# A change to a kernel

A Trainium2 kernel in raw Bass for eight cores. Each change is traced through the code before it is run; then its result is given, and at the end why.

## The inputs

From the reference program:

~~~python
kernel_name = 'mk_decoder_preln_d1_seqx_r8_8889a7'
~~~

The reference program's inputs, by name, type and shape, before any split over the cores:

~~~text
x: float32 [8, 256, 256]
ctx_2048: float32 [8, 1601, 256]
L0_attn_Wq: float32 [256, 2048]
L0_attn_Wk: float32 [256, 512]
L0_attn_Wv: float32 [256, 512]
L0_attn_Wo: float32 [2048, 256]
L0_xattn_q_w: float32 [256, 256]
L0_xattn_q_b: float32 [256]
L0_xattn_k_w: float32 [256, 256]
L0_xattn_k_b: float32 [256]
L0_xattn_v_w: float32 [256, 256]
L0_xattn_v_b: float32 [256]
L0_xattn_k_img_w: float32 [256, 256]
L0_xattn_k_img_b: float32 [256]
L0_xattn_v_img_w: float32 [256, 256]
L0_xattn_v_img_b: float32 [256]
L0_xattn_o_w: float32 [256, 256]
L0_xattn_o_b: float32 [256]
L0_xattn_norm_q_w: float32 [256]
L0_xattn_norm_k_w: float32 [256]
L0_xattn_norm_k_img_w: float32 [256]
L0_ffn_Wr: float32 [256, 8]
L0_ffn_Wg: float32 [8, 256, 256]
L0_ffn_Wu: float32 [8, 256, 256]
L0_ffn_Wd: float32 [8, 256, 256]
~~~

## The kernel

This version passes the check below. Parts that the changes do not touch are left out, as marked.

~~~python
import concourse.bass as bass
from concourse import mybir
from contextlib import ExitStack
F32 = mybir.dt.float32
BF16 = mybir.dt.bfloat16
F32R = mybir.dt.float32r
I32 = mybir.dt.int32
ALU = mybir.AluOpType
ACT = mybir.ActivationFunctionType
X_AXIS = mybir.AxisListType.X
P = 128
CORES, S, D = 8, 256, 256
NT = S // P
FT = D // P
LN_EPS, RMS_EPS = 1e-5, 1e-6
HQ, HKV, HD, WIN = 16, 4, 128, 64
NBLK = S // WIN
NSTEP = NBLK * 2
P_RING = 4
NH, XD = 16, 16
N_TXT, N_IMG = 1344, 257
NKEY = N_TXT + N_IMG
KT_TILES = -(-NKEY // P)
LAST = NKEY - (KT_TILES - 1) * P
MIX = N_TXT // P
HALF = N_TXT - MIX * P
NG = 4
HH = NH // 2
PHASES = [(0, 0), (1, 0), (0, 1), (1, 1)]
NPH = len(PHASES)
XSTEP = NPH * KT_TILES
PARTS = [(0, 0), (1, 0), (2, 0), (0, 1), (1, 1), (0, 2), (1, 2)]
QSLOT = [(0, 3), (3, 5), (5, 7)]
NPART = len(PARTS)
KROWS = XD * NPART
XROWS = KROWS + 2
MAXN = N_TXT // 3
MAX_CHUNKS = [(0, MAXN), (MAXN, MAXN), (2 * MAXN, MAXN), (N_TXT, N_IMG)]
NCHK = len(MAX_CHUNKS)
NO_SCORE = -3e38
XP_RING = 3
KW_RING = 3
CHUNKS = [(0, 2), (2, 4), (4, 6), (6, 8), (8, 10), (10, 11), (11, 13)]
NCH = len(CHUNKS)
NORM_BATCHES = [(0, 6), (6, 13)]
VW = XD + 1
E, F = 8, 256
W_RING = 4
W_RAW = 2
NEWTON = 3
def kinds_of(t):
    return [(0, 0, P)] if t < MIX else [(0, 0, HALF), (1, HALF, P)] if t == MIX else [(1, 0, key_count(t))]
def chunk_of(t):
    return next((j, t - t0) for j, (t0, t1) in enumerate(CHUNKS) if t0 <= t < t1)
def v_slots(t):
    return (t,) if t < MIX else (MIX, MIX + 1) if t == MIX else (t + 1,)
def key_count(t):
    return LAST if t == KT_TILES - 1 else P
def chunk_keys(j):
    return CHUNKS[j][0] * P, min(CHUNKS[j][1] * P, NKEY)
def key_kinds(j):
    k0, k1 = chunk_keys(j)
    return [(w, max(k0, a), min(k1, b)) for w, a, b in ((0, 0, N_TXT), (1, N_TXT, NKEY)) if max(k0, a) < min(k1, b)]
COPIED = [(0, 2, 3, 5, 6), (3,), (3,), (3,)]
COPIES = [(ph, h) for ph in range(NPH) for h in COPIED[ph]]
def maxima(ph):
    out, behind = [], []
    for h in range(HH):
        units = [("mx", ph, h, c) for c in range(NCHK)]
        out += units[:2] + behind + units[2:]
        behind = [("hm", ph, h)] if h in COPIED[ph] else []
    return out + behind
FRONT = [(("ak", 0), 0), (("ak", 1), 1), (("aq", 0), 1), (("aq", 1), 1), (("ak", 2), 1), (("ak", 3), 2), (("vt", 0), 1), (("vt", 1), 0),
         (("aq", 2), 1), (("aq", 3), 2), (("aq", 4), 1), (("kind",), 0), (("aq", 5), 1), (("aq", 6), 0), (("aq", 7), 0)]
class Context:
    def __init__(self):
        self.made, self.squared = 0, 0
        self.after = [(6, g) for g in ([("kr", 0)], [], [("sc", 0)], [("kt", 0), ("sc", 1), ("ks", 0)],
                                       [("kp", 0), ("kt", 1), ("sc", 2), ("ks", 1)], [("kp", 1), ("kt", 2), ("ks", 2)])]
        self.after += [(13, g) for g in ([("kr", 1), ("kp", 2)], [], [("sc", 3)], [("kt", 3), ("sc", 4)],
                                         [("ks", 3), ("kt", 4), ("sc", 5)], [("ks", 4), ("kt", 5), ("kp", 3), ("sc", 6)],
                                         [("ks", 5), ("kt", 6), ("kp", 4)], [("ks", 6), ("kp", 5)],
                                         [("kp", 6), ("krow", 0), ("kd", 0), ("kd", 1)])]
    def product(self):
        t = self.made
        self.made += 1
        j, i = chunk_of(t)
        last = t + 1 == CHUNKS[j][1]
        return [("kk", t)] + self.squares(t) + ([("ct", j + 2)] if last and j + 2 < NCH else [])
    def squares(self, until):
        out = [("sq", t) for t in range(self.squared, until)]
        self.squared = until
        return out
    def next(self):
        if not self.after or self.after[0][0] > self.made:
            return []
        need, group = self.after.pop(0)
        return (self.squares(need) if self.squared < need else []) + group
def schedule():
    context = Context()
    ev = [("ln",), ("ct", 0)] + context.product() + [("xt",), ("ct", 1)]
    for e, keys in FRONT:
        for _ in range(keys):
            ev += context.product()
        ev += [e] + context.next()
    early = maxima(0)
    values = [("vv", t) for t in range(KT_TILES)]
    def some(n):
        return [early.pop(0) for _ in range(min(n, len(early)))]
    behind = {3: [("o", 0, 0), ("o", 0, 1)], 4: [("o", 0, 2), ("o", 0, 3), ("x1", 0)], 5: [("xa", 0), ("xT", 0)], 6: [("q", 0), ("qsq", 0)],
# ... lines 111 to 123 left out
    ev += [("o", 1, 0), ("o", 1, 1), ("v", NSTEP - 1), ("qx", 0, 0), ("qx", 0, 1)]
    ev += [("o", 1, 2), ("qx", 0, 2), ("qx", 0, 3)] + some(8) + [("o", 1, 3)] + some(4) + [("x1", 1)]
    ev += some(5) + [("xa", 1)] + some(2) + [("xT", 1)] + some(2) + [("q", 1), ("qsq", 1)]
    ev += some(len(early)) + [("mred", 0), ("mpost", 0), ("qr", 1), ("wd", 0), ("wd", 1), ("wrd",), ("xb", 0), ("xb", 1), ("vb",)]
    mid = {s: [] for s in range(XSTEP)}
    end = {s: [] for s in range(XSTEP + 1)}
    for ph in range(1, NPH):
        s0, s1 = max(0, KT_TILES * (ph - 1) - 3), KT_TILES * ph - 3
        units = maxima(ph)
        for i, e in enumerate(units):
            at, part = divmod(i * (s1 - s0) * 3 // len(units), 3)
            (mid if part == 0 else end)[s0 + at].append(e)
        end[s1 - 1] += [("mred", ph)]
        end[s1] += [("mpost", ph)]
    for at, steps in ((2, [("qx", 1, 0), ("qx", 1, 1)]), (4, [("qx", 1, 2), ("qx", 1, 3)])):
        end[at] += steps
    for ph in range(NPH - 1):
        mid[KT_TILES * (ph + 1) + 2] += [("otr", ph)]
    for at, steps in ((30, [("atr", 0)]), (32, [("oproj", 0)]), (33, [("ln3", 0)]), (35, [("cT", 0)])):
        end[at] += steps
    for e, at in ((0, 14), (1, 24), (2, 32), (3, 40)):
        end[at] += [("ws", e), ("wd", e + W_RAW)]
    end[45] += [("wr",)]
# ... lines 147 to 150 left out
        if s and s % KT_TILES == 0:
            ev += [("oev", s // KT_TILES - 1)]
        ev += end[s]
    ev += [("pv", XSTEP - 1), ("oev", NPH - 1), ("otr", NPH - 1), ("atr", 1), ("oproj", 1), ("ln3", 1), ("cT", 1)]
    for e in range(E + 1):
        if e < E:
            ev += [("gu", e)]
# ... lines 158 to 166 left out
                ev += [("wd", e - 1 + W_RING + W_RAW)]
    return ev
SCHEDULE = schedule()
MISC1 = dict.fromkeys(("ct", "kk", "kt", "xT", "q", "qx", "mx", "mpost"), (6, 7))
MISC3 = dict.fromkeys(("mx", "mpost", "xT", "q", "qx", "otr", "atr", "oproj", "cT"), (4, 5, 7))
BANKS = [MISC1 | dict.fromkeys(("xt", "ak", "aq", "vt", "v", "vv"), (4, 5)) | {"s": (0, 1), "t": (2, 3)},
         MISC1 | {"v": (4,), "vv": (4,), "o": (5,), "s": (0, 1), "t": (2, 3), "mx": (0, 1, 2, 3)},
         MISC3 | {"st": (0, 2), "gu": (0, 2), "router": (7,), "dn": (4, 5)}]
O_BANK = 6
def bank_uses():
    used, turn, place, stretch, before = [0] * 8, {}, {}, 0, None
# ... lines 178 to 190 left out
PLACE, USED_BEFORE = bank_uses()
def decoder_layer(nc, a, out):
    ctx = ExitStack()
    with ctx:
        def sb(name, shape, dt=F32, stack=ctx):
            return stack.enter_context(nc.sbuf_tensor(name, shape, dt))
        def sem(name):
            return ctx.enter_context(nc.semaphore(name))
        X = sb("X", [P, NT, D])
        ident = sb("ident", [P, P])
# ... lines 201 to 212 left out
        Vc = sb("Vc", [P, KT_TILES + 1, NH, VW])
        ks01_wq = sb("ks01_wq", [P, 4 * NKEY])
        ks23_made = sb("ks23_made", [P, 4 * NKEY])
        KS = [m[:, :].bitcast(BF16).rearrange("p (g h n) -> p g h n", g=2, h=4) for m in (ks01_wq, ks23_made)]
# ... lines 217 to 219 left out
        QS = sb("QS", [P, NG, 4, S], BF16)
# ... lines 221 to 226 left out
        qparts = sb("qparts", [P, NT, NH, NPART, XD], BF16)
        sumsq_q = sb("sumsq_q", [P, NT])
        q_rstd = sb("q_rstd", [P, NT])
        xmax = sb("xmax", [P, NPH, HH, NCHK])
        mtop = sb("mtop", [P, 2, HH])
        mneg = sb("mneg", [P, 2 * HH])
        mT = sb("mT", [2 * HH, P], BF16)
        junk = sb("junk", [P, D])
        with ExitStack() as sa:
            XT = sb("XT", [P, FT, S], stack=sa)
# ... lines 237 to 242 left out
            XN = made[:, at[4] + 2 * D:at[4] + 2 * D + NT * D].rearrange("p (t n) -> p t n", t=NT)
# ... lines 244 to 248 left out
            VT = wv_vt[:, FT * HKV * HD:].rearrange("p (h n) -> p h n", h=HKV)
            kw = wv_vt[:, 0:KW_RING * FT * 2 * P].rearrange("p (r f n) -> p r f n", r=KW_RING, f=FT)
            wo = sb("wo", [P, HQ, D], stack=sa)
            QT = sb("QT", [P, NBLK, HQ, WIN], stack=sa)
            KT = sb("KT", [P, HKV, S], stack=sa)
            V = sb("V", [P, 3, HKV * HD], stack=sa)
            PA = sb("PA", [P, P_RING, 512], stack=sa)
            PT = sb("PT", [P, 2, 512], stack=sa)
            wk = PA[:, 0:2, :].rearrange("p r n -> p (r n)").rearrange("p (f n) -> p f n", f=FT)
            maskf = PT[:, 0, 0:3 * P].rearrange("p (m n) -> p m n", m=3)
            OT = sb("OT", [P, HQ, S], stack=sa)
# ... lines 260 to 269 left out
        with ExitStack() as sc:
            attnT = sb("attnT", [P, FT, S], stack=sc)
            XN3 = sb("XN3", [P, NT, D], stack=sc)
# ... lines 273 to 276 left out
            PX = sb("PX", [P, XP_RING, 2, 512], stack=sc)
            Osb = sb("Osb", [P, 2, S], stack=sc)
            copied = sb("copied", [P, 2, NCHK - 1, MAXN], BF16, stack=sc)
            attn = sb("attn", [P, NT, D], stack=sc)
            oinv = sb("oinv", [P, 2, 2, 4], stack=sc)
            otmp = sb("otmp", [P, 2, 2, 64], stack=sc)
# ... lines 283 to 295 left out
        psum = ctx.enter_context(nc.psum_tensor("psum", [P, 8, 512], F32))
# ... lines 297 to 312 left out
        kind_cast, kind_rows = sem("kind_cast"), [sem(f"kind_rows{i}") for i in range(2)]
# ... lines 314 to 321 left out
        copied_part, copied_max = sem("copied_part"), sem("copied_max")
        mneg_ready, m_rows = sem("mneg_ready"), sem("m_rows")
        pv_done, o_evac, attn_part = sem("pv_done"), sem("o_evac"), sem("attn_part")
# ... lines 325 to 327 left out
        c_xn, c_xhi, c_shift, c_exp = sem("c_xn"), sem("c_xhi"), sem("c_shift"), sem("c_exp")
# ... lines 329 to 331 left out
        def wait_full(eng, *e):
            b, n = PLACE[e]
            eng.wait_ge(bank_full[b], n + 1)
        def wait_read(eng, *e):
            b, n = PLACE[e]
            eng.wait_ge(bank_free[b], n + 1)
        def wait_all_read(eng, steps):
            last = {}
            for e in steps:
                b, n = PLACE[e]
                last[b] = max(last.get(b, 0), n + 1)
            for b, n in sorted(last.items()):
                eng.wait_ge(bank_free[b], n)
        def link_on(eng, semaphore):
            count = [0]
            def link(ins):
                count[0] += 1
                ins.then_inc(semaphore, 1)
                eng.wait_ge(semaphore, count[0])
            return link
        @block.sync
        def _(sp):
            def load_heads(w, n, h0, h1, done):
                sp.dma_start(w[:, :, h0 * HD:h1 * HD],
                             a[n][:, h0 * HD:h1 * HD].rearrange("(f p) n -> p f n", p=P)).then_inc(done, 16)
            def wt(name):
                return a[name].rearrange("(f p) n -> p f n", p=P)
            c_ = a["ctx"]
            def load_text(t0, t1, done):
                sp.dma_start(ctxk[:, t0:t1, :], c_[N_IMG + t0 * P:N_IMG + t1 * P, :].rearrange("(t p) d -> p t d", p=P)).then_inc(done, 16)
# ... lines 362 to 364 left out
            def load_keys(i, s):
                sp.dma_start(xk_w[i], wt(f"wT_k{s}")).then_inc(load_xk[i], 16)
                sp.dma_start(xk_b[i], a[f"L0_xattn_k{s}_b"].partition_broadcast(P)).then_inc(load_xk_b[i], 16)
# ... lines 368 to 397 left out
            for e in SCHEDULE:
                kind_, arg = e[0], e[1:]
                if kind_ == "krow":
# ... lines 401 to 406 left out
                    else:
                        wait_read(sp, "xt")
                        wait_all_read(sp, [("kk", t) for t in range(KT_TILES)])
                        wait_all_read(sp, [("vv", t) for t in range(KT_TILES)])
                    sp.dma_start(KS[half][KROWS:XROWS, :, :, :].rearrange("p g h n -> p (g h) n"),
                                 kind[:, :].unsqueeze(1).to_broadcast([2, NH // 2, NKEY])).then_inc(kind_rows[half], 16)
                elif kind_ == "kd":
                    g = arg[0]
                    half, r = divmod(g, 2)
                    for i, (pk, _) in enumerate(PARTS):
                        sp.dma_start(KS[half][XD * i:XD * (i + 1), r, :, :], kp[64 * r:64 * r + 64, pk, half, :]).then_inc(ks_loaded[g], 16)
                elif kind_ == "mpost":
                    wait_read(sp, *e)
                    half, qt = PHASES[arg[0]]
                    sp.dma_start(QS[KROWS:XROWS, 2 * half:2 * half + 2, :, qt * P:(qt + 1) * P].rearrange("p g h n -> p (g h) n"),
                                 mT[:, :]).then_inc(m_rows, 16)
                elif kind_ == "wrd":
                    sp.dma_start(wr[:, :, :], a["L0_ffn_Wr"].rearrange("(f p) n -> p f n", p=P)).then_inc(load_r, 16)
                    sp.dma_start(tri[:, :, :], a["c_tri"]).then_inc(load_r, 16)
# ... lines 426 to 439 left out
        def _(pe):
            def product(dst, stationary, moving, first, last):
                for k, (s_, m_) in enumerate(((0, 0), (0, 1), (1, 0))):
                    mm = pe.matmul(dst, stationary(s_), moving(m_), start=first and k == 0, stop=last and k == 2)
                return mm
            def project(dst, w, head):
                for f in range(FT):
                    mm = pe.matmul(dst, w[:, f, head * HD:(head + 1) * HD], XT[:, f, :], start=(f == 0), stop=(f == FT - 1))
                return mm
            pe.wait_ge(load_ident, 16)
            OBv = bank[O_BANK].rearrange("p (k q) -> p k q", k=2)
            for e in SCHEDULE:
# ... lines 452 to 578 left out
                                       identb[:, :], start=True, stop=True)
                    mm.then_inc(done, 1)
                elif kind_ == "mx":
                    ph, h, c = arg
                    half, qt = PHASES[ph]
                    g = 2 * half + h // 4
                    if (h % 4, c) == (0, 0):
                        pe.wait_ge(ks_loaded[g], 16 * NPART)
                        wait_read(pe, "qx", qt, g)
                    k0, kn = MAX_CHUNKS[c]
                    pe.matmul(dst[:, 0:kn], QS[0:KROWS, g, h % 4, qt * P:(qt + 1) * P], KS[half][0:KROWS, h // 4, h % 4, k0:k0 + kn],
                              start=True, stop=True).then_inc(done, 1)
                elif kind_ == "mpost":
                    pe.wait_ge(mneg_ready, arg[0] + 1)
                    pe.transpose(dst[0:2 * HH, 0:P], mneg[:, :], ident[:, :]).then_inc(done, 1)
                elif kind_ == "st":
                    s = arg[0]
                    ph, t = divmod(s, KT_TILES)
                    half, qt = PHASES[ph]
                    kn = key_count(t)
                    if s < 2:
                        pe.wait_ge(bank_free[b + 1], USED_BEFORE[b + 1])
                    if s == 0 or s == KT_TILES:
                        pe.wait_ge(kind_rows[half], 16)
                    if t == 0:
                        pe.wait_ge(m_rows, 16 * (ph + 1))
                    for h in range(HH):
                        mm = pe.matmul(psum[0:kn, b + h // 4, (h % 4) * P:(h % 4 + 1) * P], KS[half][0:XROWS, h // 4, h % 4, t * P:t * P + kn],
                                       QS[0:XROWS, 2 * half + h // 4, h % 4, qt * P:(qt + 1) * P], start=True, stop=True)
                    mm.then_inc(done, 1)
                elif kind_ == "pv":
                    s = arg[0]
                    ph, t = divmod(s, KT_TILES)
                    half = PHASES[ph][0]
                    kn = key_count(t)
                    if s == 0:
                        pe.wait_ge(bank_free[O_BANK], USED_BEFORE[O_BANK])
                        wait_all_read(pe, [("vv", k) for k in range(KT_TILES)])
                    if t == 0 and ph:
                        pe.wait_ge(o_evac, ph)
                    wait_read(pe, "st", s)
                    for v in v_slots(t):
                        for h in range(HH):
                            gg, r = divmod(h, 4)
                            mm = pe.matmul(OBv[32 * r:32 * r + VW, v // (MIX + 1), gg * P:(gg + 1) * P], Vc[0:kn, v, HH * half + h, :],
                                           PX[0:kn, s % XP_RING, gg, r * P:(r + 1) * P],
                                           start=(v == 0 and gg == 0), stop=(v == KT_TILES and gg == 1), skip_group_check=True,
                                           tile_position=(0, 32 * r))
                    mm.then_inc(pv_done, 1)
                elif kind_ == "otr":
                    pe.wait_ge(o_evac, arg[0] + 1)
                    for kd in range(2):
                        for gg in range(2):
                            o = (2 * kd + gg) * P
                            mm = pe.transpose(dst[:, o:o + P], Osb[:, kd, gg * P:(gg + 1) * P], ident[:, :])
                    mm.then_inc(done, 1)
                elif kind_ == "atr":
                    u = arg[0]
                    pe.wait_ge(attn_part, 2 * (u + 1))
                    for f in range(FT):
                        mm = pe.transpose(dst[:, f * P:(f + 1) * P], attn[:, u, f * P:(f + 1) * P], ident[:, :])
                    mm.then_inc(done, 1)
                elif kind_ == "oproj":
                    u = arg[0]
                    pe.wait_ge(load_xo, 32)
                    wait_read(pe, "atr", u)
                    for f in range(FT):
                        mm = pe.matmul(dst[:, 0:D], attnT[:, f, u * P:(u + 1) * P], xo_w[:, f, :], start=(f == 0), stop=(f == FT - 1))
                    mm.then_inc(done, 1)
                elif kind_ == "cT":
                    u = arg[0]
                    pe.wait_ge(c_xn, u + 1)
                    for f in range(FT):
                        mm = pe.transpose(dst[:, f * P:(f + 1) * P], XN3[:, u, f * P:(f + 1) * P], ident[:, :])
                    mm.then_inc(done, 1)
# ... lines 654 to 660 left out
                elif kind_ == "gu":
                    ex = arg[0]
                    if ex == 0:
                        wait_all_read(pe, [("cT", u) for u in range(NT)])
                    pe.wait_ge(w_lo, ex + 1)
                    for j in range(2):
# ... lines 667 to 680 left out
        def _(act):
            act.wait_ge(sums_cleared, 2)
            for e in SCHEDULE:
# ... lines 684 to 752 left out
                elif kind_ == "xT":
                    u = arg[0]
                    wait_full(act, *e)
                    act.activation(xT[:, :, u * P:(u + 1) * P], src[:, 0:D].rearrange("p (f n) -> p f n", f=FT), ACT.Copy).then_inc(done, 1)
                elif kind_ == "qsq":
                    u = arg[0]
                    wait_read(act, "q", u)
                    if u == 0:
                        act.wait_ge(sq_done, KT_TILES)
                    else:
                        act.wait_ge(qsq_done, u)
                    act.activation(junk[:, :], qraw[:, u, :], ACT.Square, accum_out=sumsq_q[:, u:u + 1]).then_inc(qsq_done, 1)
                elif kind_ == "qr":
                    u = arg[0]
                    for i, (s0, s1) in enumerate(QSLOT):
                        act.wait_ge(q_parts, 3 * u + i + 1)
                        act.activation(qparts[:, u, :, s0 + 1:s1, :],
                                       qparts[:, u, :, s0:s0 + 1, :].to_broadcast([P, NH, s1 - s0 - 1, XD]), ACT.Copy).then_inc(q_copied, 1)
                elif kind_ == "qx":
                    u, g = arg
                    wait_full(act, *e)
                    act.activation(QS[0:KROWS, g, :, u * P:(u + 1) * P], src[0:KROWS, :].rearrange("p (h n) -> p h n", h=4),
                                   ACT.Copy).then_inc(done, 1)
                elif kind_ == "mx" and arg[:2] in COPIES and arg[2] < NCHK - 1:
                    i = COPIES.index(arg[:2])
                    wait_full(act, *e)
                    if i >= 2:
                        act.wait_ge(copied_max, i - 1)
                    act.activation(copied[:, i % 2, arg[2], :], src[:, 0:MAXN], ACT.Copy).then_inc(done, 1)
                elif kind_ == "st":
                    s = arg[0]
                    kn = key_count(s % KT_TILES)
                    wait_full(act, *e)
                    if s >= XP_RING:
                        act.wait_ge(pv_done, s - XP_RING + 1)
                    act.activation(PX[0:kn, s % XP_RING, :, :], psum[0:kn, b:b + 2, :], ACT.Exp, scale=float(XD) ** -0.5).then_inc(done, 1)
                elif kind_ == "oev":
                    g = arg[0]
                    act.wait_ge(pv_done, KT_TILES * (g + 1))
                    if g:
                        wait_full(act, "otr", g - 1)
                    act.activation(Osb[:, :, :], bank[O_BANK].rearrange("p (k q) -> p k q", k=2), ACT.Copy).then_inc(o_evac, 1)
                elif kind_ == "atr":
                    wait_full(act, *e)
                    act.wait_ge(v_bias_summed, 1)
                    for f in range(FT):
                        ins = act.activation(attnT[:, f, arg[0] * P:(arg[0] + 1) * P], src[:, f * P:(f + 1) * P], ACT.Identity,
                                             bias=v_bias_sum[:, f:f + 1])
                    ins.then_inc(done, 1)
                elif kind_ == "wr":
                    act.wait_ge(load_r, 32)
# ... lines 804 to 826 left out
        def _(dve):
# ... lines 828 to 845 left out
            def layer_norm(tiles, dst):
                t0, t1 = tiles[0], tiles[-1] + 1
                for t in tiles:
                    ins = dve.bn_stats(stats[:, t, :], X[:, t, :])
                link(ins)
                for t in tiles:
                    ins = dve.bn_aggr(meanvar[:, t, :], stats[:, t, :])
                link(ins)
                inverse_root(meanvar[:, t0:t1, 1], 1.0, LN_EPS, len(tiles), rstd[:, t0:t1])
                for t in tiles:
                    ins = dve.tensor_scalar(dst[:, t, :], X[:, t, :], meanvar[:, t, 0:1], rstd[:, t:t + 1], ALU.subtract, ALU.mult)
                return ins
# ... lines 858 to 860 left out
            for e in SCHEDULE:
# ... lines 862 to 940 left out
                elif kind_ == "q":
                    u = arg[0]
                    wait_full(dve, *e)
                    dve.tensor_tensor(qraw[:, u, :], src[:, 0:D], xq_b[:, :], ALU.add).then_inc(done, 1)
                elif kind_ == "qr":
                    u = arg[0]
# ... lines 947 to 956 left out
                    dve.wait_ge(q_parts, 3 * u + 2)
                    dve.tensor_tensor(part[2], res, part[1], ALU.subtract).then_inc(q_parts, 1)
                elif kind_ == "mx":
                    ph, h, c = arg
                    if (ph, h) in COPIES and c < NCHK - 1:
                        continue
                    wait_full(dve, *e)
                    dve.tensor_reduce(xmax[:, ph, h, c:c + 1], src[:, 0:MAX_CHUNKS[c][1]], X_AXIS, ALU.max).then_inc(done, 1)
                elif kind_ == "hm":
                    wait_all_read(dve, [("mx",) + arg + (c,) for c in range(NCHK - 1)])
                    text = copied[:, COPIES.index(arg) % 2, :, :].rearrange("p c n -> p (c n)")
                    dve.tensor_scalar(text, text, NO_SCORE, NO_SCORE, ALU.max, ALU.max, accum_out=xmax[:, arg[0], arg[1], 0:1]).then_inc(copied_max, 1)
                elif kind_ == "mred":
                    ph = arg[0]
                    copies = sum(p <= ph for p, _ in COPIES)
                    dve.wait_ge(copied_max, copies)
                    wait_all_read(dve, [u for u in maxima(ph) if u[0] == "mx"])
                    dve.tensor_reduce(mtop[:, 0, :], xmax[:, ph, :, 0:NCHK - 1], X_AXIS, ALU.max)
                    link(dve.tensor_copy(mtop[:, 1, :], xmax[:, ph, :, NCHK - 1]))
                    dve.tensor_scalar(mneg[:, :], mtop[:, :, :].rearrange("p k h -> p (k h)"), -1.0, None, ALU.mult).then_inc(mneg_ready, 1)
                elif kind_ == "mpost":
                    ph = arg[0]
                    wait_full(dve, *e)
                    if ph:
                        dve.wait_ge(m_rows, 16 * ph)
                    dve.tensor_copy(mT[:, :], src[0:2 * HH, 0:P]).then_inc(done, 1)
                elif kind_ == "otr":
                    half, qt = PHASES[arg[0]]
                    wait_full(dve, *e)
                    ov = src.rearrange("p (k g h d) -> p k g h d", k=2, g=2, h=4)
                    link(dve.reciprocal(oinv[:, :, :, :], ov[:, :, :, :, XD]))
                    for kd in range(2):
                        ins = dve.tensor_tensor(otmp[:, kd, :, :].rearrange("p g (h d) -> p g h d", h=4), ov[:, kd, :, :, 0:XD],
                                                oinv[:, kd, :, :].unsqueeze(3).to_broadcast([P, 2, 4, XD]), ALU.mult)
                    ins.then_inc(done, 1)
                    wait_read(dve, *e)
                    dve.tensor_tensor(attn[:, qt, P * half:P * (half + 1)], otmp[:, 0, :, :].rearrange("p g n -> p (g n)"),
                                      otmp[:, 1, :, :].rearrange("p g n -> p (g n)"), ALU.add).then_inc(attn_part, 1)
                elif kind_ == "oproj":
                    u = arg[0]
                    wait_full(dve, *e)
                    dve.wait_ge(x_biased, u + 1)
                    dve.tensor_tensor(X[:, u, :], X[:, u, :], src[:, 0:D], ALU.add).then_inc(done, 1)
                elif kind_ == "ln3":
                    wait_read(dve, "oproj", arg[0])
                    layer_norm([arg[0]], XN3).then_inc(c_xn, 1)
                elif kind_ == "cT":
                    u = arg[0]
                    dve.wait_ge(c_xhi, u + 1)
                    dve.tensor_tensor(XT3[:, 1, :, u * P:(u + 1) * P], src[:, 0:D].rearrange("p (f n) -> p f n", f=FT),
                                      XT3[:, 0, :, u * P:(u + 1) * P].bitcast(F32), ALU.subtract).then_inc(done, 1)
                elif kind_ == "router":
                    wait_full(dve, *e)
                    lv = src[:, 0:NT * E].rearrange("p (t e) -> p t e", e=E)
                    link(dve.tensor_reduce(top[:, :], lv, X_AXIS, ALU.max))
                    dve.tensor_tensor(logit[:, :, :], lv, top[:, :].unsqueeze(2).to_broadcast([P, NT, E]), ALU.subtract).then_inc(c_shift, 1)
                elif kind_ == "gates":
                    dve.wait_ge(c_exp, 1)
# ... lines 1015 to 1050 left out
            def inverse_root(src, scale, eps, y):
                n = y.shape[1]
                v, t = (k[:, 0:n] for k in pool_newton)
                link(pool.tensor_scalar(v, src, scale, eps, ALU.mult, ALU.add))
                link(pool.tensor_tensor(y, v, minus_half[:, 0:n], ALU.pow))
                link(pool.tensor_tensor(t, y, y, ALU.mult))
                link(pool.tensor_tensor(t, t, v, ALU.mult))
                link(pool.tensor_scalar(t, t, -0.5, 1.5, ALU.mult, ALU.add))
                return pool.tensor_tensor(y, y, t, ALU.mult)
# ... lines 1060 to 1109 left out
def kernel(**inputs):
# ... lines 1111 to 1113 left out
    def constants():
        r = _np.arange(P)[:, None] % WIN
        k = _np.arange(P)[None, :]
        own = (k < WIN) & (k <= r)
        std = (k >= r + 1) & (k <= r + WIN)
        swap = ((k < WIN) & (k <= r)) | ((k >= WIN) & (k - WIN >= r + 1))
        mask = _np.stack([_np.where(m, 0.0, -1e30) for m in (own, std, swap)], 1).astype(_np.float32)
        tri = _np.broadcast_to(_np.tril(_np.ones((E, E), _np.float32), -1), (P, E, E))
        kinds = _np.zeros((2, NKEY), _np.float32)
        kinds[0, :N_TXT] = 1.0
        kinds[1, N_TXT:] = 1.0
        return {"c_ident": _np.eye(P, dtype=_np.float32), "c_mask": mask, "c_tri": _np.ascontiguousarray(tri), "c_kind": kinds}
# ... lines 1126 to 1139 left out
    aps = {n[3:]: nc.dram_tensor(n, v.shape, mybir.dt.from_np(v.dtype), kind="ExternalInput").ap() for n, v in in_maps[0].items()}
    out = nc.dram_tensor("out_x", (S, D), F32, kind="ExternalOutput").ap()
# ... lines 1142 to 1145 left out
~~~

## The check

Each version is built for the chip and then run in the instruction-level simulator with its race detector on. The run must end, and the outputs must be finite and agree with the reference within bounds. A version can fail by a data race, a semaphore race, a deadlock, NaN or inf, wrong values, a read of memory that it has not written, or a refusal by the build. The simulator fills memory that was never written with NaN and refuses most reads of bytes that still belong to an earlier tile. The race detector takes semaphore waits and drains, with what follows from them, as order. Queue order serves between TensorE's matmuls and transposes, except in the row-tile case below; on another engine it does not order a compute instruction's write after an earlier compute instruction's read, whatever the distance. It also counts as data races, when nothing orders them, two engines on one PSUM bank and 32-partition quadrant, reads included; two matmuls from different row tiles of one tiling mode into one bank and quadrant; and two Pool instructions in which different Q7 cores both read or both write the same 16 partitions, the cores being counted from each operand's start partition. A wait on an engine's compute instruction covers its earlier compute instructions. Most reads of SBUF or PSUM bytes last written under another tensor's name are refused, padding included.

## Change 1, to the kernel above

~~~diff
--- before.py
+++ after.py
@@ -25,9 +25,8 @@
 MIX = N_TXT // P
 HALF = N_TXT - MIX * P
 NG = 4
-HH = NH // 2
-PHASES = [(0, 0), (1, 0), (0, 1), (1, 1)]
-NPH = len(PHASES)
+GH = NH // NG
+NPH = NG
 XSTEP = NPH * KT_TILES
 PARTS = [(0, 0), (1, 0), (2, 0), (0, 1), (1, 1), (0, 2), (1, 2)]
 QSLOT = [(0, 3), (3, 5), (5, 7)]
@@ -61,14 +60,13 @@
 def key_kinds(j):
     k0, k1 = chunk_keys(j)
     return [(w, max(k0, a), min(k1, b)) for w, a, b in ((0, 0, N_TXT), (1, N_TXT, NKEY)) if max(k0, a) < min(k1, b)]
-COPIED = [(0, 2, 3, 5, 6), (3,), (3,), (3,)]
-COPIES = [(ph, h) for ph in range(NPH) for h in COPIED[ph]]
-def maxima(ph):
+COPIED = {(0, 0): (0, 2), (0, 1): (0, 2), (2, 0): (3,), (3, 0): (3,)}
+def maxima(g, u):
     out, behind = [], []
-    for h in range(HH):
-        units = [("mx", ph, h, c) for c in range(NCHK)]
+    for h in range(GH):
+        units = [("mx", g, u, h, c) for c in range(NCHK)]
         out += units[:2] + behind + units[2:]
-        behind = [("hm", ph, h)] if h in COPIED[ph] else []
+        behind = [("hm", g, u, h)] if h in COPIED.get((g, u), ()) else []
     return out + behind
 FRONT = [(("ak", 0), 0), (("ak", 1), 1), (("aq", 0), 1), (("aq", 1), 1), (("ak", 2), 1), (("ak", 3), 2), (("vt", 0), 1), (("vt", 1), 0),
          (("aq", 2), 1), (("aq", 3), 2), (("aq", 4), 1), (("kind",), 0), (("aq", 5), 1), (("aq", 6), 0), (("aq", 7), 0)]
@@ -103,7 +101,7 @@
         for _ in range(keys):
             ev += context.product()
         ev += [e] + context.next()
-    early = maxima(0)
+    early = maxima(0, 0) + maxima(1, 0)
     values = [("vv", t) for t in range(KT_TILES)]
     def some(n):
         return [early.pop(0) for _ in range(min(n, len(early)))]
@@ -124,23 +122,21 @@
     ev += [("o", 1, 0), ("o", 1, 1), ("v", NSTEP - 1), ("qx", 0, 0), ("qx", 0, 1)]
     ev += [("o", 1, 2), ("qx", 0, 2), ("qx", 0, 3)] + some(8) + [("o", 1, 3)] + some(4) + [("x1", 1)]
     ev += some(5) + [("xa", 1)] + some(2) + [("xT", 1)] + some(2) + [("q", 1), ("qsq", 1)]
-    ev += some(len(early)) + [("mred", 0), ("mpost", 0), ("qr", 1), ("wd", 0), ("wd", 1), ("wrd",), ("xb", 0), ("xb", 1), ("vb",)]
+    ev += some(6) + [("qr", 1)] + some(4) + [("qx", 1, 0)] + maxima(0, 1)
+    ev += [("mred", 0), ("mpost", 0), ("qx", 1, 1), ("wd", 0), ("wd", 1), ("wrd",), ("xb", 0), ("xb", 1), ("vb",)]
     mid = {s: [] for s in range(XSTEP)}
     end = {s: [] for s in range(XSTEP + 1)}
     for ph in range(1, NPH):
         s0, s1 = max(0, KT_TILES * (ph - 1) - 3), KT_TILES * ph - 3
-        units = maxima(ph)
+        units = early + maxima(1, 1) if ph == 1 else maxima(ph, 0) + maxima(ph, 1)
         for i, e in enumerate(units):
             at, part = divmod(i * (s1 - s0) * 3 // len(units), 3)
             (mid if part == 0 else end)[s0 + at].append(e)
         end[s1 - 1] += [("mred", ph)]
         end[s1] += [("mpost", ph)]
-    for at, steps in ((2, [("qx", 1, 0), ("qx", 1, 1)]), (4, [("qx", 1, 2), ("qx", 1, 3)])):
-        end[at] += steps
+    end[2] += [("qx", 1, 2), ("qx", 1, 3)]
     for ph in range(NPH - 1):
         mid[KT_TILES * (ph + 1) + 2] += [("otr", ph)]
-    for at, steps in ((30, [("atr", 0)]), (32, [("oproj", 0)]), (33, [("ln3", 0)]), (35, [("cT", 0)])):
-        end[at] += steps
     for e, at in ((0, 14), (1, 24), (2, 32), (3, 40)):
         end[at] += [("ws", e), ("wd", e + W_RAW)]
     end[45] += [("wr",)]
@@ -151,7 +147,8 @@
         if s and s % KT_TILES == 0:
             ev += [("oev", s // KT_TILES - 1)]
         ev += end[s]
-    ev += [("pv", XSTEP - 1), ("oev", NPH - 1), ("otr", NPH - 1), ("atr", 1), ("oproj", 1), ("ln3", 1), ("cT", 1)]
+    ev += [("pv", XSTEP - 1), ("oev", NPH - 1), ("otr", NPH - 1), ("atr", 0), ("atr", 1), ("oproj", 0), ("oproj", 1), ("ln3",),
+           ("cT", 0), ("cT", 1)]
     for e in range(E + 1):
         if e < E:
             ev += [("gu", e)]
@@ -167,6 +164,7 @@
                 ev += [("wd", e - 1 + W_RING + W_RAW)]
     return ev
 SCHEDULE = schedule()
+COPIES = [e[1:] for e in SCHEDULE if e[0] == "hm"]
 MISC1 = dict.fromkeys(("ct", "kk", "kt", "xT", "q", "qx", "mx", "mpost"), (6, 7))
 MISC3 = dict.fromkeys(("mx", "mpost", "xT", "q", "qx", "otr", "atr", "oproj", "cT"), (4, 5, 7))
 BANKS = [MISC1 | dict.fromkeys(("xt", "ak", "aq", "vt", "v", "vv"), (4, 5)) | {"s": (0, 1), "t": (2, 3)},
@@ -227,10 +225,10 @@
         qparts = sb("qparts", [P, NT, NH, NPART, XD], BF16)
         sumsq_q = sb("sumsq_q", [P, NT])
         q_rstd = sb("q_rstd", [P, NT])
-        xmax = sb("xmax", [P, NPH, HH, NCHK])
-        mtop = sb("mtop", [P, 2, HH])
-        mneg = sb("mneg", [P, 2 * HH])
-        mT = sb("mT", [2 * HH, P], BF16)
+        xmax = sb("xmax", [P, NPH, GH, NT, NCHK])
+        mtop = sb("mtop", [P, 2, GH, NT])
+        mneg = sb("mneg", [P, 2 * GH * NT])
+        mT = sb("mT", [2 * GH * NT, P], BF16)
         junk = sb("junk", [P, D])
         with ExitStack() as sa:
             XT = sb("XT", [P, FT, S], stack=sa)
@@ -417,9 +415,7 @@
                         sp.dma_start(KS[half][XD * i:XD * (i + 1), r, :, :], kp[64 * r:64 * r + 64, pk, half, :]).then_inc(ks_loaded[g], 16)
                 elif kind_ == "mpost":
                     wait_read(sp, *e)
-                    half, qt = PHASES[arg[0]]
-                    sp.dma_start(QS[KROWS:XROWS, 2 * half:2 * half + 2, :, qt * P:(qt + 1) * P].rearrange("p g h n -> p (g h) n"),
-                                 mT[:, :]).then_inc(m_rows, 16)
+                    sp.dma_start(QS[KROWS:XROWS, arg[0], :, :], mT[:, :]).then_inc(m_rows, 16)
                 elif kind_ == "wrd":
                     sp.dma_start(wr[:, :, :], a["L0_ffn_Wr"].rearrange("(f p) n -> p f n", p=P)).then_inc(load_r, 16)
                     sp.dma_start(tri[:, :, :], a["c_tri"]).then_inc(load_r, 16)
@@ -579,62 +575,58 @@
                                        identb[:, :], start=True, stop=True)
                     mm.then_inc(done, 1)
                 elif kind_ == "mx":
-                    ph, h, c = arg
-                    half, qt = PHASES[ph]
-                    g = 2 * half + h // 4
-                    if (h % 4, c) == (0, 0):
+                    g, u, h, c = arg
+                    if (h, c) == (0, 0):
                         pe.wait_ge(ks_loaded[g], 16 * NPART)
-                        wait_read(pe, "qx", qt, g)
+                        wait_read(pe, "qx", u, g)
                     k0, kn = MAX_CHUNKS[c]
-                    pe.matmul(dst[:, 0:kn], QS[0:KROWS, g, h % 4, qt * P:(qt + 1) * P], KS[half][0:KROWS, h // 4, h % 4, k0:k0 + kn],
+                    pe.matmul(dst[:, 0:kn], QS[0:KROWS, g, h, u * P:(u + 1) * P], KS[g // 2][0:KROWS, g % 2, h, k0:k0 + kn],
                               start=True, stop=True).then_inc(done, 1)
                 elif kind_ == "mpost":
                     pe.wait_ge(mneg_ready, arg[0] + 1)
-                    pe.transpose(dst[0:2 * HH, 0:P], mneg[:, :], ident[:, :]).then_inc(done, 1)
+                    pe.transpose(dst[0:2 * GH * NT, 0:P], mneg[:, :], ident[:, :]).then_inc(done, 1)
                 elif kind_ == "st":
                     s = arg[0]
-                    ph, t = divmod(s, KT_TILES)
-                    half, qt = PHASES[ph]
+                    g, t = divmod(s, KT_TILES)
                     kn = key_count(t)
                     if s < 2:
                         pe.wait_ge(bank_free[b + 1], USED_BEFORE[b + 1])
-                    if s == 0 or s == KT_TILES:
-                        pe.wait_ge(kind_rows[half], 16)
+                    if t == 0 and g % 2 == 0:
+                        pe.wait_ge(kind_rows[g // 2], 16)
                     if t == 0:
-                        pe.wait_ge(m_rows, 16 * (ph + 1))
-                    for h in range(HH):
-                        mm = pe.matmul(psum[0:kn, b + h // 4, (h % 4) * P:(h % 4 + 1) * P], KS[half][0:XROWS, h // 4, h % 4, t * P:t * P + kn],
-                                       QS[0:XROWS, 2 * half + h // 4, h % 4, qt * P:(qt + 1) * P], start=True, stop=True)
+                        pe.wait_ge(m_rows, 16 * (g + 1))
+                    for h in range(GH):
+                        mm = pe.matmul(psum[0:kn, b + h // 2, (h % 2) * S:(h % 2 + 1) * S], KS[g // 2][0:XROWS, g % 2, h, t * P:t * P + kn],
+                                       QS[0:XROWS, g, h, :], start=True, stop=True)
                     mm.then_inc(done, 1)
                 elif kind_ == "pv":
                     s = arg[0]
-                    ph, t = divmod(s, KT_TILES)
-                    half = PHASES[ph][0]
+                    g, t = divmod(s, KT_TILES)
                     kn = key_count(t)
                     if s == 0:
                         pe.wait_ge(bank_free[O_BANK], USED_BEFORE[O_BANK])
                         wait_all_read(pe, [("vv", k) for k in range(KT_TILES)])
-                    if t == 0 and ph:
-                        pe.wait_ge(o_evac, ph)
+                    if t == 0 and g:
+                        pe.wait_ge(o_evac, g)
                     wait_read(pe, "st", s)
                     for v in v_slots(t):
-                        for h in range(HH):
-                            gg, r = divmod(h, 4)
-                            mm = pe.matmul(OBv[32 * r:32 * r + VW, v // (MIX + 1), gg * P:(gg + 1) * P], Vc[0:kn, v, HH * half + h, :],
-                                           PX[0:kn, s % XP_RING, gg, r * P:(r + 1) * P],
-                                           start=(v == 0 and gg == 0), stop=(v == KT_TILES and gg == 1), skip_group_check=True,
-                                           tile_position=(0, 32 * r))
+                        for h in range(GH):
+                            mm = pe.matmul(OBv[32 * h:32 * h + VW, v // (MIX + 1), :], Vc[0:kn, v, GH * g + h, :],
+                                           PX[0:kn, s % XP_RING, h // 2, (h % 2) * S:(h % 2 + 1) * S],
+                                           start=(v == 0), stop=(v == KT_TILES), skip_group_check=True,
+                                           tile_position=(0, 32 * h))
                     mm.then_inc(pv_done, 1)
                 elif kind_ == "otr":
                     pe.wait_ge(o_evac, arg[0] + 1)
                     for kd in range(2):
-                        for gg in range(2):
-                            o = (2 * kd + gg) * P
-                            mm = pe.transpose(dst[:, o:o + P], Osb[:, kd, gg * P:(gg + 1) * P], ident[:, :])
+                        for u in range(NT):
+                            o = (2 * kd + u) * P
+                            mm = pe.transpose(dst[:, o:o + P], Osb[:, kd, u * P:(u + 1) * P], ident[:, :])
                     mm.then_inc(done, 1)
                 elif kind_ == "atr":
                     u = arg[0]
-                    pe.wait_ge(attn_part, 2 * (u + 1))
+                    if u == 0:
+                        pe.wait_ge(attn_part, NG)
                     for f in range(FT):
                         mm = pe.transpose(dst[:, f * P:(f + 1) * P], attn[:, u, f * P:(f + 1) * P], ident[:, :])
                     mm.then_inc(done, 1)
@@ -647,7 +639,7 @@
                     mm.then_inc(done, 1)
                 elif kind_ == "cT":
                     u = arg[0]
-                    pe.wait_ge(c_xn, u + 1)
+                    pe.wait_ge(c_xn, 1)
                     for f in range(FT):
                         mm = pe.transpose(dst[:, f * P:(f + 1) * P], XN3[:, u, f * P:(f + 1) * P], ident[:, :])
                     mm.then_inc(done, 1)
@@ -773,12 +765,12 @@
                     wait_full(act, *e)
                     act.activation(QS[0:KROWS, g, :, u * P:(u + 1) * P], src[0:KROWS, :].rearrange("p (h n) -> p h n", h=4),
                                    ACT.Copy).then_inc(done, 1)
-                elif kind_ == "mx" and arg[:2] in COPIES and arg[2] < NCHK - 1:
-                    i = COPIES.index(arg[:2])
+                elif kind_ == "mx" and arg[:3] in COPIES and arg[3] < NCHK - 1:
+                    i = COPIES.index(arg[:3])
                     wait_full(act, *e)
                     if i >= 2:
                         act.wait_ge(copied_max, i - 1)
-                    act.activation(copied[:, i % 2, arg[2], :], src[:, 0:MAXN], ACT.Copy).then_inc(done, 1)
+                    act.activation(copied[:, i % 2, arg[3], :], src[:, 0:MAXN], ACT.Copy).then_inc(done, 1)
                 elif kind_ == "st":
                     s = arg[0]
                     kn = key_count(s % KT_TILES)
@@ -957,49 +949,50 @@
                     dve.wait_ge(q_parts, 3 * u + 2)
                     dve.tensor_tensor(part[2], res, part[1], ALU.subtract).then_inc(q_parts, 1)
                 elif kind_ == "mx":
-                    ph, h, c = arg
-                    if (ph, h) in COPIES and c < NCHK - 1:
+                    g, u, h, c = arg
+                    if (g, u, h) in COPIES and c < NCHK - 1:
                         continue
                     wait_full(dve, *e)
-                    dve.tensor_reduce(xmax[:, ph, h, c:c + 1], src[:, 0:MAX_CHUNKS[c][1]], X_AXIS, ALU.max).then_inc(done, 1)
+                    dve.tensor_reduce(xmax[:, g, h, u, c:c + 1], src[:, 0:MAX_CHUNKS[c][1]], X_AXIS, ALU.max).then_inc(done, 1)
                 elif kind_ == "hm":
                     wait_all_read(dve, [("mx",) + arg + (c,) for c in range(NCHK - 1)])
                     text = copied[:, COPIES.index(arg) % 2, :, :].rearrange("p c n -> p (c n)")
-                    dve.tensor_scalar(text, text, NO_SCORE, NO_SCORE, ALU.max, ALU.max, accum_out=xmax[:, arg[0], arg[1], 0:1]).then_inc(copied_max, 1)
+                    dve.tensor_scalar(text, text, NO_SCORE, NO_SCORE, ALU.max, ALU.max, accum_out=xmax[:, arg[0], arg[2], arg[1], 0:1]).then_inc(copied_max, 1)
                 elif kind_ == "mred":
-                    ph = arg[0]
-                    copies = sum(p <= ph for p, _ in COPIES)
-                    dve.wait_ge(copied_max, copies)
-                    wait_all_read(dve, [u for u in maxima(ph) if u[0] == "mx"])
-                    dve.tensor_reduce(mtop[:, 0, :], xmax[:, ph, :, 0:NCHK - 1], X_AXIS, ALU.max)
-                    link(dve.tensor_copy(mtop[:, 1, :], xmax[:, ph, :, NCHK - 1]))
-                    dve.tensor_scalar(mneg[:, :], mtop[:, :, :].rearrange("p k h -> p (k h)"), -1.0, None, ALU.mult).then_inc(mneg_ready, 1)
+                    g = arg[0]
+                    copies = [i + 1 for i, c in enumerate(COPIES) if c[0] == g]
+                    if copies:
+                        dve.wait_ge(copied_max, copies[-1])
+                    wait_all_read(dve, [e for u in range(NT) for e in maxima(g, u) if e[0] == "mx"])
+                    dve.tensor_reduce(mtop[:, 0, :, :], xmax[:, g, :, :, 0:NCHK - 1], X_AXIS, ALU.max)
+                    link(dve.tensor_copy(mtop[:, 1, :, :], xmax[:, g, :, :, NCHK - 1]))
+                    dve.tensor_scalar(mneg[:, :], mtop[:, :, :, :].rearrange("p k h u -> p (k h u)"), -1.0, None, ALU.mult).then_inc(mneg_ready, 1)
                 elif kind_ == "mpost":
                     ph = arg[0]
                     wait_full(dve, *e)
                     if ph:
                         dve.wait_ge(m_rows, 16 * ph)
-                    dve.tensor_copy(mT[:, :], src[0:2 * HH, 0:P]).then_inc(done, 1)
+                    dve.tensor_copy(mT[:, :], src[0:2 * GH * NT, 0:P]).then_inc(done, 1)
                 elif kind_ == "otr":
-                    half, qt = PHASES[arg[0]]
                     wait_full(dve, *e)
-                    ov = src.rearrange("p (k g h d) -> p k g h d", k=2, g=2, h=4)
+                    ov = src.rearrange("p (k u h d) -> p k u h d", k=2, u=NT, h=GH)
                     link(dve.reciprocal(oinv[:, :, :, :], ov[:, :, :, :, XD]))
                     for kd in range(2):
-                        ins = dve.tensor_tensor(otmp[:, kd, :, :].rearrange("p g (h d) -> p g h d", h=4), ov[:, kd, :, :, 0:XD],
-                                                oinv[:, kd, :, :].unsqueeze(3).to_broadcast([P, 2, 4, XD]), ALU.mult)
+                        ins = dve.tensor_tensor(otmp[:, kd, :, :].rearrange("p u (h d) -> p u h d", h=GH), ov[:, kd, :, :, 0:XD],
+                                                oinv[:, kd, :, :].unsqueeze(3).to_broadcast([P, NT, GH, XD]), ALU.mult)
                     ins.then_inc(done, 1)
                     wait_read(dve, *e)
-                    dve.tensor_tensor(attn[:, qt, P * half:P * (half + 1)], otmp[:, 0, :, :].rearrange("p g n -> p (g n)"),
-                                      otmp[:, 1, :, :].rearrange("p g n -> p (g n)"), ALU.add).then_inc(attn_part, 1)
+                    dve.tensor_tensor(attn[:, :, GH * XD * arg[0]:GH * XD * (arg[0] + 1)], otmp[:, 0, :, :], otmp[:, 1, :, :],
+                                      ALU.add).then_inc(attn_part, 1)
                 elif kind_ == "oproj":
                     u = arg[0]
                     wait_full(dve, *e)
                     dve.wait_ge(x_biased, u + 1)
                     dve.tensor_tensor(X[:, u, :], X[:, u, :], src[:, 0:D], ALU.add).then_inc(done, 1)
                 elif kind_ == "ln3":
-                    wait_read(dve, "oproj", arg[0])
-                    layer_norm([arg[0]], XN3).then_inc(c_xn, 1)
+                    for u in range(NT):
+                        wait_read(dve, "oproj", u)
+                    layer_norm([0, 1], XN3).then_inc(c_xn, 1)
                 elif kind_ == "cT":
                     u = arg[0]
                     dve.wait_ge(c_xhi, u + 1)
~~~

### Trace

1. Hunks in order.
- Constants: `HH`, `PHASES` go; `GH = 4`, `NPH = NG = 4`. XSTEP stays 52.
- `COPIED` becomes a dict keyed by (g, u); `maxima(g, u)` emits `("mx", g, u, h, c)`.
- `schedule`: `early` is group 0 and 1 of query tile 0; qr/qx for tile 1 move up; atr/oproj/ln3/cT move to the end.
- `COPIES` is read off the schedule.
- `xmax`, `mtop` are reshaped; `mneg`, `mT` are rewritten in the new names.
- SP `mpost`: target is `QS[KROWS:XROWS, g, :, :]`.
- PE: mx, mpost, st, pv, otr, atr, cT are re-indexed.
- ACT: the `copied` tests use 3-tuples.
- DVE: mx, hm, mred, mpost, otr, ln3 follow the new layout.

2. Sizes. `xmax` was 4·8·4 = 128 floats per partition and is 4·4·2·4 = 128. `mtop` was 16, is 16; `mneg` 16; `mT` 16 rows. Space is unchanged.

3. Early list. `maxima(0,0)` has 16 mx and 2 hm = 18; `maxima(1,0)` has 16; total 34. The printed calls take 8+4+5+2+2+6+4 = 31. Is group 0 complete before `("mred", 0)`? 31 ≥ 18, and `maxima(0, 1)` is emitted whole just before it; any `some` call in left-out lines only takes more. The rest goes in `early + maxima(1, 1)`, after all pops. Nothing is dropped.

4. Are the qx steps before their readers? `mx` at (h, c) = (0, 0) waits `wait_read(pe, "qx", u, g)`. For (0,0) and (1,0): qx 0,0 and 0,1 precede. For (0,1): qx 1,0 is directly before it, behind qr 1. For (1,1): qx 1,1 precedes all steps. For g = 2, s0 = 10, and qx 1,2 sits at `end[2]`. For g = 3, s0 = 23. `kd` 2 and 3 are scheduled in left-out lines; the old phase 1 (half 1, s0 = 0) already read groups 2 and 3 from step 0, so that load is early enough.

5. Does qr 1 moving up form a cycle? PE qx waits for ACT/DVE work of qr 1, which depends on q 1 and qsq 1, both earlier in the one list that all engines walk. No printed wait looks forward. Were DVE scratch shared by qr 0 and qr 1: many mx reductions on DVE lie between; PE waits for their bank to be free and DVE then waits for the next full, so a later DVE instruction is behind the old ones. The printed chain serves without the old mred.

6. Copy ring. hm order: (0,0,0), (0,0,2), (0,1,0), (0,1,2), (2,0,3), (3,0,3). For i = 2, ACT waits `copied_max >= 1`, meaning hm 0 is done with slot 0; for i = 5, it waits 4, meaning hm 3 is done with slot 1. (2,0,3) is the last head, so its hm is the trailing `behind`. Membership tests compare `arg[:3]` with `e[1:]`, both 3-tuples. `copied` lives in the later stack over the closed first one: is it written earlier than before? The first 18 early units match the old ones position for position (old heads 0 and 2 copied at the same places), and head 3 is no longer copied there. The first writes are no earlier.

7. mred. g = 0 waits `copied_max` 4; g = 1 has no copy and waits none; g = 2 waits 5; g = 3 waits 6. Old hm writes reach chunk 0 only, so chunks 1 and 2 of a copied head need an initial fill; that fill is in left-out lines, and the full-tensor size is unchanged. Reduction: in [P,4,2,3], out [P,4,2]. Copy: [P,4,2] to [P,4,2]. `link` on the copy waits for both. Overwriting `mtop` at the next mred: mpost's `wait_full` on DVE follows PE's `mneg_ready` wait, so the read is over. The same chain protects `mneg`.

8. mT DMA. Row order is k·8 + h·2 + u, columns 128. Destination [2, 4, 256] read flat is k, h, u·128+n. The orders agree, 2048 elements each. Are unequal shapes refused? The old one was [2, 8, 128] against [16, 128], also unequal, but its last dims agreed; now 256 meets 128. The target's 256 is a contiguous run that splits at 128. The Trainium skill does not say how the builder treats this; a small risk remains. `mT` reuse: DVE waits `m_rows` 16·ph.

9. st. Head h: bank b + h//2, columns (h%2)·256 to +256; h = 3 ends at 512. Each output fits one bank. Every matmul is a complete single one with start, so clearing bits loses nothing. Key operand `KS[g // 2][.., g % 2, h]`. kind rows: g = 0 waits half 0, g = 2 (s = 26) waits half 1; g = 1 and 3 reuse them. qx for both tiles is covered, since PE waited on each (g, u) in mx before mred g. ACT Exp still reads b:b+2 and writes 2×512.

10. pv. Head h owns quadrant h, 17 rows from 32h, one 256-column output. At v = 0, start clears the quadrant's whole bank. Kind 1 begins at v = 11: 11//11 = 1, columns 256..511, bits clear, so it overwrites, as the Trainium skill's PSUM page describes. v = 13 is last, and at t = 10 slots 10 and 11 both run. Is there a second start that wipes a partial? Only one start per quadrant and group. The next group waits `o_evac >= g`. Row tile is 0 for all, so no row-tile clash. PX index: bank h//2, (h%2)·256, matching st.

11. otr. Osb[:, kd, u·128..] goes to columns (2kd+u)·128, inner 32h+d. View `(k u h d)` gives d = 32 and column 16 holds the sum. `oinv` [P,2,2,4] and `otmp` [P,2,2,64] fit. attn columns 64g + 16h: head 4g+h, the old order. `link(reciprocal)` waits past the prior group's add before `otmp` is rewritten, and `wait_read` covers the sums. PSUM is the only source in memory for one input of each product.

12. Tail. atr 0 waits `attn_part` 4, reached by four otr steps; atr 1 follows on PE. oproj u waits atr u read. Banks 4, 5, 7 rotate: oproj waits only for reads of earlier events. ln3 waits both oproj reads, then `layer_norm([0, 1], XN3)` processes both tiles with links between stages; inverse_root is left out. One `c_xn` increment sits on the last instruction and covers the first; both cT wait 1. If a left-out line waited for `c_xn` 2 it would stall; none is printed.

13. bank_uses is left out; it assigns banks from the list, and kinds used per stretch remain in its tables as printed. Left-out uses of `HH` or `PHASES` cannot be seen and are not assumed.

14. Weighing: no printed line gives a fault. The riskiest access is the new 256-column layout: pv's per-quadrant start with the kind 1 half left to cleared bits, closed by `start=(v == 0)` on its own quadrant, and the mT DMA order, closed by `p (k h u)`. The residual doubts are the DMA's unequal last dims, the xmax fill and unseen waits. The forecast is a pass.

Verdict before the run: it passes the check (chance of passing: 83 in 100).

### Result

The version passed the check.

## Why change 1 passed

A near version deadlocked:

~~~text
DeadlockException: Deadlock detected!
simulate(): machine quiescent with 21 timeline(s) still parked — deadlock:
  core 0 I-132: parked on SemWait { wait: SyncWait { sync_type: semaphore, id: 115, ant_name: Some("bank_free7"), wait_mode: sem_ge_imm, wait_value: Some(18), wait_reg: None }, receive_overhead_ns: 0 }
  core 0 I-2180: parked on SemWait { wait: SyncWait { sync_type: semaphore, id: 172, ant_name: Some("copied_max"), wait_mode: sem_ge_imm, wait_value: Some(4), wait_reg: None }, receive_overhead_ns: 8 }
[cut]
~~~

From that version to this one:

~~~diff
--- before.py
+++ after.py
@@ -61,5 +61,5 @@
     k0, k1 = chunk_keys(j)
     return [(w, max(k0, a), min(k1, b)) for w, a, b in ((0, 0, N_TXT), (1, N_TXT, NKEY)) if max(k0, a) < min(k1, b)]
-COPIED = {(0, 0): (0, 2), (1, 0): (0, 2), (0, 1): (0, 2), (2, 0): (3,), (3, 0): (3,)}
+COPIED = {(0, 0): (0, 2), (0, 1): (0, 2), (2, 0): (3,), (3, 0): (3,)}
 def maxima(g, u):
     out, behind = [], []
~~~

The riskiest place is the two-slot `copied` ring. `i = COPIES.index(arg[:3])` takes its number from the order of the `hm` events, while the ScalarE writes follow the order of the `mx` events. `act.wait_ge(copied_max, i - 1)` is safe only if no `hm` that it counts has its own copies later on ScalarE.

The near version also copied heads 0 and 2 of `(1, 0)`. The printed `some` calls take 31 units. Unit 25 is `("hm", 1, 0, 0)`, and units 28 to 31 are the four `mx` of head 2, but `("hm", 1, 0, 2)` is unit 34. It therefore falls after the whole of `maxima(0, 1)`. `COPIES` then begins (0,0,0), (0,0,2), (1,0,0), (0,1,0), (0,1,2), (1,0,2), so head (1,0,2) has i = 5 and waits for `copied_max` 4.

That count comes from `("hm", 0, 1, 0)`, whose copies stand later on ScalarE. The message shows exactly this wait value; no other printed wait has it. The printed lines do not place the `bank_free7` wait: `bank_uses` is left out in part, and it could be a TensorE wait for a bank or the `wait_read` that SP makes for an `mpost`. Either would be held up behind the ScalarE wait.

The passing line `COPIED = {(0, 0): (0, 2), (0, 1): (0, 2), (2, 0): (3,), (3, 0): (3,)}` leaves no copied head across the split, so each wait names an earlier maximum. The deciding rule comes from the code, and the message confirms it.

On a chip. No chip run of this version is shown, and a pass in the simulator leaves that open.

The trace in hindsight. The forecast was right. Step 6 decided it: it listed the six `hm` events in order and worked the waits 1 and 4 for i = 2 and i = 5. It did not ask whether the copies are written in that same order, nor tie the ring to the 31 units of step 3, so the main risk closed only in part. The pass settles the doubts over the `mT` DMA's unequal last dims, the fill of `xmax` and an unseen wait on `c_xn`. Steps 4, 5, 7, 12 and 13 leaned on left-out lines, the `xmax` fill most of all.

To carry over. When a ring's slot and wait number come from the order of its readers, and a schedule splits or interleaves their groups, list the writers' order beside it and check that no wait names a reader whose own writer comes later on the waiting engine.
